# Prologue load order on the sync engine: x blocks, first-group weight chunks and context chunks

A Trainium2 kernel in raw Bass, reviewed for correctness before it was run.

## The reference

~~~python
import numpy as np
import jax
import jax.numpy as jnp
def _softmax(x, axis=-1):
    return jax.nn.softmax(x, axis=axis)
def _gelu(x):
    return jax.nn.gelu(x, approximate=True)
def _silu(x):
    return jax.nn.silu(x)
def _sigmoid(x):
    return jax.nn.sigmoid(x)
def _layernorm(x, axis=-1, eps=1e-05):
    m = jnp.mean(x, axis=axis, keepdims=True)
    v = jnp.var(x, axis=axis, keepdims=True)
    return (x - m) / jnp.sqrt(v + eps)
def _scatter_add(tgt, idx, src, axis=0):
    return tgt.at[idx].add(src)
def _segment_sum(src, seg, n):
    return jax.ops.segment_sum(src, seg, n)
kernel_name = 'mk_xattn_ffn_d1_seqx_r4_aa7a8a'
def setup_inputs(seed: int=0):
    np.random.seed(seed)
    _w = jnp.asarray
    def _rec_inputs():
        import jax
        import jax.numpy as jnp
        _rk = jax.random.key(seed)
        x = -4.161e-06 + 1 * jax.random.normal(jax.random.fold_in(_rk, 1), (4, 512, 512), jnp.float32)
        _lenS = 512 - jax.random.randint(jax.random.fold_in(_rk, 7), (4,), 0, max(1, 512 // 4) + 1, jnp.int32)
        _lenS2 = 512 - jax.random.randint(jax.random.fold_in(_rk, 8), (4,), 0, max(1, 512 // 4) + 1, jnp.int32)
        _ctx_2048P = jax.random.normal(jax.random.fold_in(_rk, 11), (4, 16, 512), jnp.float32)
        _ctx_2048c = jax.random.dirichlet(jax.random.fold_in(_rk, 511), 0.3 * jnp.ones((16,), jnp.float32), (4, 512))
        _ctx_2048t = jnp.einsum('bsk,bkd->bsd', _ctx_2048c, _ctx_2048P)
        _ctx_2048t = _ctx_2048t * jax.lax.rsqrt(jnp.mean(jnp.square(_ctx_2048t)) + 1e-12) * 0.953939
        ctx_2048 = -0.000192764 + 0.999654 * (_ctx_2048t + 0.3 * jax.random.normal(jax.random.fold_in(_rk, 611), (4, 512, 512), jnp.float32))
        return (x, ctx_2048)
    x, ctx_2048 = _rec_inputs()
    def _L0_xattn_setup():
        import jax, jax.numpy as jnp
        import numpy as np
        FP8_MAX = 448.0
        EPS = 1e-05
        def _fp8_roundtrip(x):
            return x.astype(jnp.float8_e4m3fn).astype(jnp.float32)
        def _div_clamp_fp8(x, scale):
            y = jnp.clip(x.astype(jnp.float32) / scale, -FP8_MAX, FP8_MAX)
            y = y.astype(jnp.bfloat16).astype(jnp.float32)
            return _fp8_roundtrip(y)
        def _ln(x, w, b):
            mu = jnp.mean(x, axis=-1, keepdims=True)
            var = jnp.mean(jnp.square(x - mu), axis=-1, keepdims=True)
            return (x - mu) * jax.lax.rsqrt(var + EPS) * w + b
        def _fp8_linear_pertensor(x, wq, w_scale, in_scale):
            xq = _div_clamp_fp8(x, in_scale)
            return jnp.einsum('bsi,oi->bso', xq * in_scale, wq) * w_scale
        def _gqa(q, k, v):
            scale = 1.0 / np.sqrt(q.shape[-1])
            scores = jnp.einsum('bsghd,btgd->bghst', q, k) * scale
            p = jax.nn.softmax(scores, axis=-1)
            return jnp.einsum('bghst,btgd->bsghd', p, v)
        key = jax.random.key(seed)
        ks = jax.random.split(key, 8)
        B, S, SC, H, NH, G, D = (2, 512, 128, 512, 16, 8, 128)
        def qw(k, out_f, in_f):
            w = jax.random.normal(k, (out_f, in_f), jnp.float32) * 0.02
            sc = jnp.max(jnp.abs(w)) / FP8_MAX
            return (_fp8_roundtrip(w / sc), sc.astype(jnp.float32))
        wq, wq_s = qw(ks[0], NH * D, H)
        wqx, wqx_s = qw(ks[1], NH * D, H)
        wk, wk_s = qw(ks[2], G * D, H)
        wv, wv_s = qw(ks[3], G * D, H)
        wproj, wp_s = qw(ks[4], H, 2 * NH * D)
        return {'hidden_states': jax.random.normal(ks[5], (B, S, H), jnp.float32), 'cond': jax.random.normal(ks[6], (B, SC, H), jnp.float32), 'ln_w': jnp.ones((H,), jnp.float32), 'ln_b': jnp.zeros((H,), jnp.float32), 'wq': wq, 'wq_scale': wq_s, 'q_in_scale': jnp.full((H,), 0.05, jnp.float32), 'wqx': wqx, 'wqx_scale': wqx_s, 'qx_in_scale': jnp.full((H,), 0.05, jnp.float32), 'wk': wk, 'wk_scale': wk_s, 'k_in_scale': jnp.full((H,), 0.05, jnp.float32), 'wv': wv, 'wv_scale': wv_s, 'v_in_scale': jnp.full((H,), 0.05, jnp.float32), 'w_kv_x': jax.random.normal(ks[7], (2 * G * D, H), jnp.float32) * 0.02, 'qln_w': jnp.ones((D,), jnp.float32), 'qln_b': jnp.zeros((D,), jnp.float32), 'kln_w': jnp.ones((D,), jnp.float32), 'kln_b': jnp.zeros((D,), jnp.float32), 'qxln_w': jnp.ones((D,), jnp.float32), 'qxln_b': jnp.zeros((D,), jnp.float32), 'kxln_w': jnp.ones((D,), jnp.float32), 'kxln_b': jnp.zeros((D,), jnp.float32), 'wproj': wproj, 'proj_w_scale': wp_s, 'proj_in_scale': jnp.asarray(0.05, jnp.float32), 'proj_smooth': jnp.full((2 * NH * D,), 0.05, jnp.float32)}
    _L0_xattn_all = _L0_xattn_setup()
    _L0_xattn_in = {k: v for k, v in _L0_xattn_all.items() if k in ('ln_w', 'ln_b', 'wq', 'wq_scale', 'q_in_scale', 'wqx', 'wqx_scale', 'qx_in_scale', 'wk', 'wk_scale', 'k_in_scale', 'wv', 'wv_scale', 'v_in_scale', 'w_kv_x', 'qln_w', 'qln_b', 'kln_w', 'kln_b', 'qxln_w', 'qxln_b', 'kxln_w', 'kxln_b', 'wproj', 'proj_w_scale', 'proj_in_scale', 'proj_smooth')}
    del _L0_xattn_all
    def _L0_ffn_setup():
        import jax, jax.numpy as jnp
        import numpy as np
        DIM = 512
        HID = 1408
        ZERO_POINT = 128.0
        def _qlinear(x, wq, scale):
            W = (wq.astype(jnp.float32) - ZERO_POINT) * scale[:, None]
            return jnp.einsum('bsd,hd->bsh', x, W)
        key = jax.random.key(seed)
        ks = jax.random.split(key, 7)
        B, S = (4, 512)
        sg = jax.random.uniform(ks[1], (HID,)) * (0.02 / np.sqrt(DIM)) + 0.0001
        su = jax.random.uniform(ks[3], (HID,)) * (0.02 / np.sqrt(DIM)) + 0.0001
        sd = jax.random.uniform(ks[5], (DIM,)) * (0.02 / np.sqrt(HID)) + 0.0001
        return {'x': jax.random.normal(ks[0], (B, S, DIM), dtype=jnp.float32), 'wq_gate': jax.random.randint(ks[2], (HID, DIM), 0, 64, dtype=jnp.int32), 's_gate': sg, 'wq_up': jax.random.randint(ks[4], (HID, DIM), 0, 64, dtype=jnp.int32), 's_up': su, 'wq_down': jax.random.randint(ks[6], (DIM, HID), 0, 64, dtype=jnp.int32), 's_down': sd}
    _L0_ffn_all = _L0_ffn_setup()
    _L0_ffn_in = {k: v for k, v in _L0_ffn_all.items() if k in ('wq_gate', 's_gate', 'wq_up', 's_up', 'wq_down', 's_down')}
    del _L0_ffn_all
    return {'x': x, 'ctx_2048': ctx_2048, 'L0_xattn_ln_w': _L0_xattn_in['ln_w'], 'L0_xattn_ln_b': _L0_xattn_in['ln_b'], 'L0_xattn_wq': _L0_xattn_in['wq'], 'L0_xattn_wq_scale': _L0_xattn_in['wq_scale'], 'L0_xattn_q_in_scale': _L0_xattn_in['q_in_scale'], 'L0_xattn_wqx': _L0_xattn_in['wqx'], 'L0_xattn_wqx_scale': _L0_xattn_in['wqx_scale'], 'L0_xattn_qx_in_scale': _L0_xattn_in['qx_in_scale'], 'L0_xattn_wk': _L0_xattn_in['wk'], 'L0_xattn_wk_scale': _L0_xattn_in['wk_scale'], 'L0_xattn_k_in_scale': _L0_xattn_in['k_in_scale'], 'L0_xattn_wv': _L0_xattn_in['wv'], 'L0_xattn_wv_scale': _L0_xattn_in['wv_scale'], 'L0_xattn_v_in_scale': _L0_xattn_in['v_in_scale'], 'L0_xattn_w_kv_x': _L0_xattn_in['w_kv_x'], 'L0_xattn_qln_w': _L0_xattn_in['qln_w'], 'L0_xattn_qln_b': _L0_xattn_in['qln_b'], 'L0_xattn_kln_w': _L0_xattn_in['kln_w'], 'L0_xattn_kln_b': _L0_xattn_in['kln_b'], 'L0_xattn_qxln_w': _L0_xattn_in['qxln_w'], 'L0_xattn_qxln_b': _L0_xattn_in['qxln_b'], 'L0_xattn_kxln_w': _L0_xattn_in['kxln_w'], 'L0_xattn_kxln_b': _L0_xattn_in['kxln_b'], 'L0_xattn_wproj': _L0_xattn_in['wproj'], 'L0_xattn_proj_w_scale': _L0_xattn_in['proj_w_scale'], 'L0_xattn_proj_in_scale': _L0_xattn_in['proj_in_scale'], 'L0_xattn_proj_smooth': _L0_xattn_in['proj_smooth'], 'L0_ffn_wq_gate': _L0_ffn_in['wq_gate'], 'L0_ffn_s_gate': _L0_ffn_in['s_gate'], 'L0_ffn_wq_up': _L0_ffn_in['wq_up'], 'L0_ffn_s_up': _L0_ffn_in['s_up'], 'L0_ffn_wq_down': _L0_ffn_in['wq_down'], 'L0_ffn_s_down': _L0_ffn_in['s_down']}
def reference(x, ctx_2048, L0_xattn_ln_w, L0_xattn_ln_b, L0_xattn_wq, L0_xattn_wq_scale, L0_xattn_q_in_scale, L0_xattn_wqx, L0_xattn_wqx_scale, L0_xattn_qx_in_scale, L0_xattn_wk, L0_xattn_wk_scale, L0_xattn_k_in_scale, L0_xattn_wv, L0_xattn_wv_scale, L0_xattn_v_in_scale, L0_xattn_w_kv_x, L0_xattn_qln_w, L0_xattn_qln_b, L0_xattn_kln_w, L0_xattn_kln_b, L0_xattn_qxln_w, L0_xattn_qxln_b, L0_xattn_kxln_w, L0_xattn_kxln_b, L0_xattn_wproj, L0_xattn_proj_w_scale, L0_xattn_proj_in_scale, L0_xattn_proj_smooth, L0_ffn_wq_gate, L0_ffn_s_gate, L0_ffn_wq_up, L0_ffn_s_up, L0_ffn_wq_down, L0_ffn_s_down):
    import jax
    import jax.numpy as jnp
    def _L0_xattn_ref(hidden_states, cond, ln_w, ln_b, wq, wq_scale, q_in_scale, wqx, wqx_scale, qx_in_scale, wk, wk_scale, k_in_scale, wv, wv_scale, v_in_scale, w_kv_x, qln_w, qln_b, kln_w, kln_b, qxln_w, qxln_b, kxln_w, kxln_b, wproj, proj_w_scale, proj_in_scale, proj_smooth):
        import jax, jax.numpy as jnp
        import numpy as np
        FP8_MAX = 448.0
        EPS = 1e-05
        def _fp8_roundtrip(x):
            return x.astype(jnp.float8_e4m3fn).astype(jnp.float32)
        def _div_clamp_fp8(x, scale):
            y = jnp.clip(x.astype(jnp.float32) / scale, -FP8_MAX, FP8_MAX)
            y = y.astype(jnp.bfloat16).astype(jnp.float32)
            return _fp8_roundtrip(y)
        def _ln(x, w, b):
            mu = jnp.mean(x, axis=-1, keepdims=True)
            var = jnp.mean(jnp.square(x - mu), axis=-1, keepdims=True)
            return (x - mu) * jax.lax.rsqrt(var + EPS) * w + b
        def _fp8_linear_pertensor(x, wq, w_scale, in_scale):
            xq = _div_clamp_fp8(x, in_scale)
            return jnp.einsum('bsi,oi->bso', xq * in_scale, wq) * w_scale
        def _gqa(q, k, v):
            scale = 1.0 / np.sqrt(q.shape[-1])
            scores = jnp.einsum('bsghd,btgd->bghst', q, k) * scale
            p = jax.nn.softmax(scores, axis=-1)
            return jnp.einsum('bghst,btgd->bsghd', p, v)
        b, s, _ = hidden_states.shape
        sc = cond.shape[1]
        d = qln_w.shape[0]
        nh = wq.shape[0] // d
        g = wk.shape[0] // d
        hpg = nh // g
        ln_out = _ln(hidden_states, ln_w, ln_b)
        q = _fp8_linear_pertensor(ln_out, wq, wq_scale, q_in_scale).reshape(b, s, g, hpg, d)
        q = _ln(q, qln_w, qln_b)
        k = _fp8_linear_pertensor(ln_out, wk, wk_scale, k_in_scale).reshape(b, s, g, d)
        k = _ln(k, kln_w, kln_b)
        v = _fp8_linear_pertensor(ln_out, wv, wv_scale, v_in_scale).reshape(b, s, g, d)
        core = _gqa(q, k, v).reshape(b, s, nh * d)
        qx = _fp8_linear_pertensor(ln_out, wqx, wqx_scale, qx_in_scale).reshape(b, s, g, hpg, d)
        qx = _ln(qx, qxln_w, qxln_b)
        kvx = jnp.einsum('bsi,oi->bso', cond, w_kv_x)
        kx, vx = jnp.split(kvx, 2, axis=-1)
        kx = _ln(kx.reshape(b, sc, g, d), kxln_w, kxln_b)
        vx = vx.reshape(b, sc, g, d)
        xout = _gqa(qx, kx, vx).reshape(b, s, nh * d)
        cat = jnp.concatenate([core, xout], axis=-1)
        catq = _div_clamp_fp8(cat, proj_smooth)
        return jnp.einsum('bsi,oi->bso', catq, wproj) * (proj_in_scale * proj_w_scale)
    def _L0_ffn_ref(x, wq_gate, s_gate, wq_up, s_up, wq_down, s_down):
        import jax, jax.numpy as jnp
        import numpy as np
        DIM = 512
        HID = 1408
        ZERO_POINT = 128.0
        def _qlinear(x, wq, scale):
            W = (wq.astype(jnp.float32) - ZERO_POINT) * scale[:, None]
            return jnp.einsum('bsd,hd->bsh', x, W)
        gate = _qlinear(x, wq_gate, s_gate)
        gate = jax.nn.silu(gate)
        up = _qlinear(x, wq_up, s_up)
        return _qlinear(gate * up, wq_down, s_down)
    x = x + _L0_xattn_ref(_layernorm(x, axis=-1), ctx_2048, L0_xattn_ln_w, L0_xattn_ln_b, L0_xattn_wq, L0_xattn_wq_scale, L0_xattn_q_in_scale, L0_xattn_wqx, L0_xattn_wqx_scale, L0_xattn_qx_in_scale, L0_xattn_wk, L0_xattn_wk_scale, L0_xattn_k_in_scale, L0_xattn_wv, L0_xattn_wv_scale, L0_xattn_v_in_scale, L0_xattn_w_kv_x, L0_xattn_qln_w, L0_xattn_qln_b, L0_xattn_kln_w, L0_xattn_kln_b, L0_xattn_qxln_w, L0_xattn_qxln_b, L0_xattn_kxln_w, L0_xattn_kxln_b, L0_xattn_wproj, L0_xattn_proj_w_scale, L0_xattn_proj_in_scale, L0_xattn_proj_smooth)
    x = x + _L0_ffn_ref(_layernorm(x, axis=-1), L0_ffn_wq_gate, L0_ffn_s_gate, L0_ffn_wq_up, L0_ffn_s_up, L0_ffn_wq_down, L0_ffn_s_down)
    return x
_drawn_inputs = setup_inputs
def setup_inputs(seed=0):
    import zlib
    import numpy as np
    out = dict(_drawn_inputs(seed))
    spreads = {'L0_xattn_ln_w': (1.0, 0.6),
     'L0_xattn_ln_b': (0.0, 0.1),
     'L0_xattn_q_in_scale': (0.05000000074505806, 0.6),
     'L0_xattn_qx_in_scale': (0.05000000074505806, 0.6),
     'L0_xattn_k_in_scale': (0.05000000074505806, 0.6),
     'L0_xattn_v_in_scale': (0.05000000074505806, 0.6),
     'L0_xattn_qln_w': (1.0, 0.6),
     'L0_xattn_qln_b': (0.0, 0.8),
     'L0_xattn_kln_w': (1.0, 0.6),
     'L0_xattn_kln_b': (0.0, 0.8),
     'L0_xattn_qxln_w': (1.0, 0.6),
     'L0_xattn_qxln_b': (0.0, 0.692),
     'L0_xattn_kxln_w': (1.0, 0.6),
     'L0_xattn_kxln_b': (0.0, 0.8),
     'L0_xattn_proj_smooth': (0.05000000074505806, 0.2)}
    factors = {'L0_ffn_s_up': 2.936, 'L0_ffn_s_down': 3.076}
    for name, (base, spread) in spreads.items():
        noise = np.random.default_rng([zlib.crc32(name.encode()), seed]).standard_normal(out[name].shape)
        drawn = base * np.exp(spread * noise) if base else spread * noise
        out[name] = jnp.asarray(drawn.astype(out[name].dtype))
    for name, factor in factors.items():
        out[name] = (out[name] * factor).astype(out[name].dtype)
    return out
~~~

## The kernel before

This version passed the check below.

Parts that the change does not touch are left out, as marked.

~~~python
from contextlib import ExitStack
import numpy as np
import concourse.bass as bass
from concourse import mybir
F32 = mybir.dt.float32
BF16 = mybir.dt.bfloat16
I16 = mybir.dt.int16
I32 = mybir.dt.int32
ALU = mybir.AluOpType
ACT = mybir.ActivationFunctionType
AX_X = mybir.AxisListType.X
P = 128
B, T, DM = 4, 512, 512
NTOK = B * T
G, D = 8, 128
HPG = 2
NH = G * HPG
CH = DM // P
TT = T // P
HID = 1408
HC = HID // P
SETS = 4
GW = 8 * D
STAGE_SIZE = 4 * DM
HEADS = 2 * HPG
UNITS = HEADS * TT
TILES = 2 * TT
EPS = 1e-5
FP8_MAX = 448.0
EXPONENT = 0x7F80
MIN_BINADE = 2.0 ** -6
KEEP4 = 24.0
FREE = 1
W_FREE = 2
Z_FREE = 2 * 2
COLS = {}
# ... lines 37 to 40 left out
NCOLS = sum(n for _, n in COLS.values())
def block_kernel(nc, x, ctx_t, w_group, w_proj, w_gate, w_up, w_down, cols, s_down, out):
    x_tiles = x.rearrange("(b t p) d -> b p t d", b=B, p=P)
    out_tiles = out.rearrange("(b t p) d -> b t p d", b=B, p=P)
    ctx_chunks = ctx_t.rearrange("(c p) t -> c p t", p=P)
    wg_chunks = w_group.rearrange("g (c p) n -> g c p n", p=P)
    heads_dram = nc.dram_tensor("quantised_heads", (B, G, P, HEADS * T), BF16, kind="Internal").ap()
    stack = ExitStack()
    with stack:
        def sb(name, shape, dt):
            return stack.enter_context(nc.sbuf_tensor(name, shape, dt))
        def psum(name):
            return stack.enter_context(nc.psum_tensor(name, [P, 512], F32))
        def sem(name):
            return stack.enter_context(nc.semaphore(name))
# ... lines 56 to 101 left out
        PART, PAR = CH * GW, 2 * CH * GW
# ... lines 103 to 120 left out
        mag4 = carve([2, SETS * T], BF16)
        sum4 = carve([2, SETS * T], BF16)
        ctx_raw = carve([NTOK], F32)
        rscale = mag4[:, 0, 0:2 * SETS * CH].bitcast(F32)
        carve = Carve(local)
        qk_hi = carve([2, 2, 3, T], BF16)
        qk_lo = carve([2, 2, 3, T], BF16)
        v_hi = carve([2, 2, TT, D], BF16)
        v_lo = carve([2, 2, TT, D], BF16)
        pt_hi = carve([2, TT, T], BF16)
        pt_lo = carve([2, TT, T], BF16)
        heads = carve([HEADS, T], BF16)
        y = carve([2, T], BF16)
        mag = carve([T], BF16)
        summed = carve([T], BF16)
        p_exp = carve([2, T], F32)
        p_norm = carve([2, T], F32)
        sq = carve([3 * D], F32)
        qn = carve([2, 3 * D], F32)
        qk_full = carve([3 * D], F32)
        carve = Carve(local)
        x1 = carve([2 * TT * DM], F32)
        z3 = carve([TT, DM], F32)
        y_out = carve([2, DM], F32)
        sdown = carve([DM], F32)
        h_hi = carve([HC, T], BF16)
        h_lo = carve([HC, T], BF16)
        zt_hi = carve([CH, T], BF16)
        zt_lo = carve([CH, T], BF16)
        ps_s = [psum(f"ps_s{i}") for i in range(2)]
        ps_pt = [psum(f"ps_pt{i}") for i in range(2)]
        ps_pj = [psum(f"ps_pj{i}") for i in range(2)]
        ps_qt = psum("ps_qt")
        ps_o = psum("ps_o")
        ps_up = [ps_qt, ps_o]
        EARLY_BANKS = [*ps_pj, ps_qt]
        def raw(c):
            return w_raw[:, bass.ds((c % 2) * GW, GW)]
        waited_act = sem("waited_act")
        waited_dve = sem("waited_dve")
        cols_in = sem("cols_in")
        ident_zero = sem("ident_zero")
        ones_set = sem("ones_set")
        const_ready = sem("const_ready")
        scales_ready = sem("scales_ready")
        x_loaded = sem("x_loaded")
        ctx_loaded = sem("ctx_loaded")
        ctx_hi_done = sem("ctx_hi_done")
        ctx_lo_done = sem("ctx_lo_done")
        ln_step = sem("ln_step")
        ln_var = sem("ln_var")
        ln_rstd = sem("ln_rstd")
        ln_z = sem("ln_z")
        zt_done = sem("zt_done")
        y4_done = sem("y4_done")
        quant_step = sem("quant_step")
        xq_even = sem("xq_even")
        xq_odd = sem("xq_odd")
        w_loaded = sem("w_loaded")
        w_step = sem("w_step")
        w_centred = sem("w_centred")
        w_scaled = sem("w_scaled")
        w_hi_done = sem("w_hi_done")
        w_ready = sem("w_ready")
        proj_done = sem("proj_done")
        sq_done = sem("sq_done")
        vhi_done = sem("vhi_done")
        vlo_done = sem("vlo_done")
        red_done = sem("red_done")
        var_done = sem("var_done")
        rstd_done = sem("rstd_done")
        qn_done = sem("qn_done")
        qt_done = sem("qt_done")
        full_done = sem("full_done")
        qklo_done = sem("qklo_done")
        s_done = sem("s_done")
        max_done = sem("max_done")
        exp_done = sem("exp_done")
        rsum_done = sem("rsum_done")
        norm_done = sem("norm_done")
        pt_done = sem("pt_done")
        pthi_done = sem("pthi_done")
        ptlo_done = sem("ptlo_done")
        pv_done = sem("pv_done")
        y_done = sem("y_done")
        heads_done = sem("heads_done")
        heads_stored = sem("heads_stored")
        stage_loaded = [sem(f"stage_loaded{i}") for i in range(2)]
        stage_done = sem("stage_done")
        early_done = sem("early_done")
        sdown_in = sem("sdown_in")
        heads_back = sem("heads_back")
        x_back = sem("x_back")
        pj_done = sem("pj_done")
        x1_done = sem("x1_done")
        z3t_done = sem("z3t_done")
        zthi_done = sem("zthi_done")
        ztlo_done = sem("ztlo_done")
        gate_done = sem("gate_done")
        up_done = sem("up_done")
        silu_done = sem("silu_done")
        hid_done = sem("hid_done")
        hhi_done = sem("hhi_done")
        hlo_done = sem("hlo_done")
        down_done = sem("down_done")
        scaled_done = sem("scaled_done")
        out_ready = sem("out_ready")
        out_stored = [sem(f"out_stored{i}") for i in range(2)]
        LN_STEPS = 2 * TT
        QUANT_STEPS = 4
        EARLY_ROW = G * HEADS - PAR // DM
        EARLY_PIECES = (G * HEADS - EARLY_ROW) // (GW // DM)
        ROWS = STAGE_SIZE // DM
        PROJ_PIECES = EARLY_ROW // ROWS
        N_STAGE = PROJ_PIECES + 2 * CH + -(-HC // ROWS)
        SLOTS = B * UNITS
        GROUP_TILES = B * TILES
        GROUP_HEADS = B * HEADS
        MAX_LAG, EXP_LAG, SUM_LAG, NORM_LAG = 1, 1, 2, 2
        TURN_LAG, HI_LAG, LO_LAG = 3, 4, 4
        PV_LAG, Y_LAG, QUANT_LAG, STORE_LAG = 6, 9, 10, 11
        SQ_LAG, VAR_LAG, QN_LAG = 1, 1, 2
        QT_LAG, QK_LAG, REST_LAG = 5, 6, 6
        PREP_FIRST, PREP_STEP = 4, 10
        SUMS_LAG, CENTRE_LAG, SCALE_LAG, W_HI_LAG, W_LO_LAG = 2, 2, 3, 4, 5
        TAIL = 4 + STORE_LAG
        EARLY_SLOTS = [2 + 5 * n for n in range(EARLY_PIECES)]
        CONVERT_LAG = 3
        STAGE_SLOTS = [SLOTS - UNITS + 2 + 2 * n for n in range(PROJ_PIECES)]
        STAGE_SLOTS += [SLOTS + CONVERT_LAG + n for n in range(TAIL - CONVERT_LAG - 3)]
        CONVERT_SLOTS = [slot + CONVERT_LAG for slot in STAGE_SLOTS]
        HEADS_SLOT = STORE_LAG + SLOTS - UNITS
        EARLY_TILES, EARLY_FIRST = 3, SLOTS + 3
        EARLY_STEP = -(-EARLY_TILES * G * HEADS // (SLOTS + TAIL - EARLY_FIRST))
        def slots(last):
            return range(SLOTS + (TAIL if last else 0))
        def unit_at(slot, lag, first):
            u = slot - lag
            return [u] if u < SLOTS and (u >= 0 or not first) else []
        def head_at(slot, lag, first):
            u = slot - lag - (TT - 1)
            return [u // TT] if u % TT == 0 and u < SLOTS and (u >= 0 or not first) else []
        def tile_at(slot, lag, first, last):
            k, odd = divmod(slot - lag - 1, 2)
            n = GROUP_TILES - TILES if last else GROUP_TILES
            return [k] if not odd and k < n and (k >= 0 or not first) else []
        def prep_at(slot, lag, last):
            return [c for c in range(CH) if PREP_FIRST + PREP_STEP * c + lag == slot and not last]
        def tile_place(k):
            return (k // TILES + 1) % 2, k % TILES
        def stage_pieces(wp_d, wg_d, wu_d, wd_d):
            pieces = []
            v = wp_d.rearrange("(f p) n -> p f n", p=P)
            for r in range(0, EARLY_ROW, ROWS):
                pieces.append((v[:, r:r + ROWS], wp[:, r:r + ROWS], 0.0))
            for k, src in enumerate((wg_d, wu_d)):
                v = src.rearrange("(c p) n -> p c n", p=P)
                for c in range(CH):
                    pieces.append((v[:, c:c + 1], wgu[:, c:c + 1, k * HID:(k + 1) * HID], -128.0))
            v = wd_d.rearrange("(c p) n -> p c n", p=P)
            for r in range(0, HC, ROWS):
                rows = slice(r, min(r + ROWS, HC))
                pieces.append((v[:, rows], wd[:, rows], -128.0))
            return pieces
        def early_piece(n):
            r = EARLY_ROW + n * (GW // DM)
            rows = slice(r, r + GW // DM)
            return w_proj.rearrange("(f p) n -> p f n", p=P)[:, rows], wp[:, rows]
        block = stack.enter_context(nc.Block())
        @block.sync
        def _(sp):
            for first in (x_loaded, w_loaded, heads_stored, *out_stored):
                sp.sem_inc(first, 16 * FREE)
            sp.dma_start(col[:], cols).then_inc(cols_in, 16)
            def load_x(b):
                sp.wait_ge(x_loaded, 16 * (b + FREE))
                sp.wait_ge(ln_z, 2 * b - 3 + Z_FREE)
                x_dst = local[:, bass.ds((b % 2) * (2 * TT * DM), 2 * TT * DM)].bitcast(F32)
                sp.dma_start(x_dst.rearrange("p (t d) -> p t d", t=TT),
                             x_tiles[bass.ds(b, 1)].rearrange("o p t d -> (o p) t d")).then_inc(x_loaded, 16)
            def load_chunks(b):
                sp.wait_ge(w_loaded, 16 * (b + FREE))
                sp.wait_ge(w_ready, b - 1 + W_FREE)
                sp.dma_start(raw(b), wg_chunks[0, bass.ds(b, 1)].rearrange("o p n -> (o p) n")).then_inc(w_loaded, 16)
                sp.wait_ge(ctx_lo_done, b + FREE)
                sp.dma_start(ctx_raw[:], ctx_chunks[bass.ds(b, 1)].rearrange("o p t -> (o p) t")).then_inc(ctx_loaded, 16)
            load_x(0)
            load_chunks(0)
            with sp.Fori(1, B) as b:
                load_x(b)
                load_chunks(b)
            def stage_load(n):
                src, dst, _ = pieces[n]
                if n >= 2:
                    sp.wait_ge(stage_done, n - 1)
                rows, width = src.shape[1], src.shape[2]
                view = stage[:, n % 2, 0:rows * width].bitcast(src.dtype)
                sp.dma_start(view.rearrange("p (r w) -> p r w", w=width), src).then_inc(stage_loaded[n % 2], 16)
            pieces = stage_pieces(w_proj, w_gate, w_up, w_down)
            def group(g, first, last):
                for slot in slots(last):
                    for c in prep_at(slot, -PREP_FIRST, last):
                        sp.wait_ge(w_loaded, 16 * (CH * g + CH + c + FREE))
                        sp.wait_ge(w_ready, CH * g + CH + c - 1 + W_FREE)
                        src = wg_chunks[bass.ds(g + 1, 1), c].rearrange("o p n -> (o p) n")
                        sp.dma_start(raw(c), src).then_inc(w_loaded, 16)
                    for H in head_at(slot, STORE_LAG, first):
                        if H % HEADS == HEADS - 1:
                            sp.wait_ge(heads_done, GROUP_HEADS * g + H + 1)
                            dst = heads_dram[H // HEADS % B, bass.ds(g + H // GROUP_HEADS, 1)]
                            sp.dma_start(dst.rearrange("o p n -> (o p) n"), heads.rearrange("p h t -> p (h t)"))\
                                .then_inc(heads_stored, 16)
                    if last and slot in EARLY_SLOTS:
                        n = EARLY_SLOTS.index(slot)
                        if n == 0:
                            sp.wait_ge(w_ready, CH * G + W_FREE)
                        sp.wait_ge(w_loaded, 16 * (CH * G + n + FREE))
                        if n >= 2:
                            sp.wait_ge(early_done, n - 1)
                        src, dst = early_piece(n)
                        sp.dma_start(raw(n).rearrange("p (r w) -> p r w", w=DM), src).then_inc(w_loaded, 16)
                    if last and slot in STAGE_SLOTS:
                        if slot == STAGE_SLOTS[0]:
                            sp.wait_ge(proj_done, GROUP_TILES * G)
                        stage_load(STAGE_SLOTS.index(slot))
                    if last and slot == HEADS_SLOT:
                        sp.wait_ge(heads_stored, 16 * (B * (G - 1) + 1 + FREE))
                        sp.dma_start(heads_in.rearrange("p g h t -> p g (h t)"),
                                     heads_dram[0].rearrange("g p n -> p g n")).then_inc(heads_back, 16)
                        sp.dma_start(x_res[:], x_tiles[0]).then_inc(x_back, 16)
            group(0, True, False)
            with sp.Fori(1, G - 1) as g:
                group(g, False, False)
            group(G - 1, False, True)
            for n in range(len(STAGE_SLOTS), N_STAGE):
                stage_load(n)
            sp.wait_ge(heads_done, B * HEADS * G)
            sp.dma_start(sdown[:], s_down).then_inc(sdown_in, 16)
            def store(b, tt):
                sp.wait_ge(out_ready, TT * b + tt + 1)
                dst = out_tiles[b, tt] if isinstance(b, int) else out_tiles[bass.ds(b, 1), tt].rearrange("o p d -> (o p) d")
                sp.dma_start(dst, y_out[:, tt % 2]).then_inc(out_stored[tt % 2], 16)
            sp.wait_ge(heads_stored, 16 * (B * G + FREE))
            with sp.Fori(1, B) as b:
                sp.wait_ge(pj_done, TT * b)
                sp.dma_start(heads_in.rearrange("p g h t -> p g (h t)"),
                             heads_dram[bass.ds(b, 1)].rearrange("o g p n -> p (o g) n")).then_inc(heads_back, 16)
                sp.wait_ge(x1_done, TT * b)
                sp.dma_start(x_res[:], x_tiles[bass.ds(b, 1)].rearrange("o p t d -> (o p) t d")).then_inc(x_back, 16)
                for tt in range(TT):
                    store(b - 1, tt)
            for tt in range(TT):
                store(B - 1, tt)
            for stored in out_stored:
                sp.wait_ge(stored, 16 * (B * TT // 2 + FREE))
        @block.tensor
        def _(pe):
            mm, tr = nc.tensor.matmul, nc.tensor.transpose
            pe.wait_ge(const_ready, 1)
            with pe.Fori(0, B) as b:
                pe.wait_ge(ln_z, 2 * b + 2 + Z_FREE)
                for c in range(CH):
                    if c >= 2:
                        pe.wait_ge(y4_done, CH * b + c - 1)
                    for tt in range(TT):
                        last = tr(ps_pt[c % 2][:, tt * P:(tt + 1) * P], z2[:, tt, c * P:(c + 1) * P], ident[:])
                    last.then_inc(zt_done, 1)
            def w_at(par, part, c, at, n):
                start = part * PART + c * GW + at
                return w_bf[:, bass.ds(par * PAR, PAR)][:, start:start + n]
            def project(b, i, half, par, t):
                c0 = i % TT
                tok = slice(b * T + c0 * P, b * T + (c0 + 1) * P)
                dst = ps_pj[i % 2]
                if half == 0 and not (isinstance(t, int) and t < 2):
                    pe.wait_ge(qn_done, t - 1)
                cross = i >= TT
                jobs = []
                if not cross:
                    jobs.append((0, 256, [(xq[:, 0, c, tok], c, part) for c in range(CH) for part in range(2)]))
                    jobs.append((256, 128, [(xq[:, 2, c, tok], c, part) for c in range(CH) for part in range(2)]))
                    jobs.append((384, 128, [(xq[:, 3, c, tok], c, part) for c in range(CH) for part in range(2)]))
                else:
                    jobs.append((0, 256, [(xq[:, 1, c, tok], c, part) for c in range(CH) for part in range(2)]))
                    jobs.append((256, 256, [(ctx_hi[:, c, tok], c, part) for c in range(CH) for part in range(2)] +
                                           [(ctx_lo[:, c, tok], c, 0) for c in range(CH)]))
                for at, n, terms in (jobs[:1] if half == 0 else jobs[1:]):
                    for k, (lhs, c, part) in enumerate(terms):
                        last = mm(dst[:, at:at + n], lhs, w_at(par, part, c, cross * 512 + at, n),
                                  start=(k == 0), stop=(k == len(terms) - 1))
                if half == 1:
                    last.then_inc(proj_done, 1)
            def out_matmul(bank, tt, f):
                last = mm(bank[:], heads_in[:, f // HEADS, f % HEADS, tt * P:(tt + 1) * P], wp[:, f],
                          start=(f == 0), stop=(f == G * HEADS - 1))
                if f == G * HEADS - 1:
                    last.then_inc(pj_done, 1)
            def turn_qk(i, t):
                pe.wait_ge(qn_done, t + 1)
                pe.wait_ge(full_done, t)
                for h in range(3):
                    last = tr(ps_qt[:, h * D:(h + 1) * D], qn[:, i % 2, h * D:(h + 1) * D], ident[:])
                last.then_inc(qt_done, 1)
            pe.wait_ge(w_ready, CH + W_FREE)
            pe.wait_ge(xq_even, CH // 2)
            pe.wait_ge(xq_odd, CH // 2 + FREE)
            for i in range(TILES):
                if i == TT:
                    pe.wait_ge(ctx_lo_done, CH + FREE)
                for half in range(2):
                    project(0, i, half, 0, i)
                if i >= 1:
                    turn_qk(i - 1, i - 1)
            turn_qk(TILES - 1, TILES - 1)
            pe.wait_ge(xq_even, B * CH // 2)
            pe.wait_ge(xq_odd, B * CH // 2 + FREE)
            def group(g, first, last):
                for slot in slots(last):
                    for u in unit_at(slot, PV_LAG + TT - 1, first):
                        H, tc = u // TT, u % TT
                        b, head = H // HEADS, H % HEADS
                        cross = head // HPG
                        if tc == 0:
                            pe.wait_ge(ptlo_done, SLOTS * g + TT * (H + 1))
                            pe.wait_ge(y_done, GROUP_HEADS * g + H + FREE)
                        vh, vl = v_hi[:, b % 2, cross, tc], v_lo[:, b % 2, cross, tc]
                        ph, pl = pt_hi[:, H % 2, tc], pt_lo[:, H % 2, tc]
                        mm(ps_o[:], vh, ph, start=(tc == 0), stop=False)
                        mm(ps_o[:], vh, pl, start=False, stop=False)
                        last_mm = mm(ps_o[:], vl, ph, start=False, stop=(tc == TT - 1))
                        if tc == TT - 1:
                            last_mm.then_inc(pv_done, 1)
                    for k in tile_at(slot, QT_LAG, first, last):
                        turn_qk(tile_place(k)[1], GROUP_TILES * g + TILES + k)
                    k, half = slot // 2, slot % 2
                    if k < (GROUP_TILES - TILES if last else GROUP_TILES):
                        b, i = k // TILES, k % TILES
                        if k == GROUP_TILES - TILES and half == 0:
                            pe.wait_ge(w_ready, CH * g + 2 * CH + W_FREE)
                        project((b + 1) % B, i, half, (g + 1) % 2 if b == B - 1 else g % 2, GROUP_TILES * g + TILES + k)
                    if last and slot >= EARLY_FIRST:
                        if slot == EARLY_FIRST:
                            pe.wait_ge(early_done, EARLY_PIECES)
                            pe.wait_ge(stage_done, PROJ_PIECES)
                            pe.wait_ge(heads_back, 16)
                            pe.wait_ge(full_done, GROUP_TILES * G)
                            pe.wait_ge(qn_done, GROUP_TILES * G)
                        at = EARLY_STEP * (slot - EARLY_FIRST)
                        for n in range(at, min(at + EARLY_STEP, EARLY_TILES * G * HEADS)):
                            out_matmul(EARLY_BANKS[n // (G * HEADS)], n // (G * HEADS), n % (G * HEADS))
                    for u in unit_at(slot, 0, first):
                        b, head, qt = u // UNITS, u // TT % HEADS, u % TT
                        cross, hh = head // HPG, head % HPG
                        if u % (UNITS // 2) == 0:
                            pe.wait_ge(qklo_done, TILES * (B * g + b) + TT * (1 + cross))
                        if not first or u >= 2:
                            pe.wait_ge(exp_done, SLOTS * g + u - 1)
                        qs = slice(qt * P, (qt + 1) * P)
                        q_h, q_l = qk_hi[:, b % 2, cross, hh, qs], qk_lo[:, b % 2, cross, hh, qs]
                        k_h, k_l = qk_hi[:, b % 2, cross, 2], qk_lo[:, b % 2, cross, 2]
                        mm(ps_s[u % 2][:], q_h, k_h, start=True, stop=False)
                        mm(ps_s[u % 2][:], q_h, k_l, start=False, stop=False)
                        mm(ps_s[u % 2][:], q_l, k_h, start=False, stop=True).then_inc(s_done, 1)
                    for u in unit_at(slot, TURN_LAG, first):
                        pe.wait_ge(norm_done, SLOTS * g + u + 1)
                        if not first or u >= 2:
                            pe.wait_ge(ptlo_done, SLOTS * g + u - 1)
                        for tc in range(TT):
                            last_tr = tr(ps_pt[u % 2][:, tc * P:(tc + 1) * P], p_norm[:, u % 2, tc * P:(tc + 1) * P],
                                         ident[:])
                        last_tr.then_inc(pt_done, 1)
            group(0, True, False)
            with pe.Fori(1, G - 1) as g:
                group(g, False, False)
            group(G - 1, False, True)
# ... lines 496 to 538 left out
            gate_up(0)
            with pe.Fori(1, B) as b:
                out_projection(b)
                down(b - 1, True)
# ... lines 543 to 546 left out
        def _(act):
            a = nc.scalar.activation
            act.sem_inc(y_done, FREE)
            def weight_hi(par, c, count):
                act.wait_ge(w_scaled, count)
                act.sem_inc(waited_act, 1)
                a(w_bf[:, bass.ds(par * PAR + c * GW, GW)], raw(c), ACT.Copy).then_inc(w_hi_done, 1)
            act.wait_ge(scales_ready, 1)
            def scale_chunk(b, c):
# ... lines 556 to 563 left out
            def ctx_part(b):
                act.wait_ge(ctx_loaded, 16 * (b + 1))
                act.sem_inc(waited_act, 1)
                a(ctx_hi[:, bass.ds(b, 1)].rearrange("p o t -> p (o t)"), ctx_raw[:], ACT.Copy).then_inc(ctx_hi_done, 1)
            with act.Fori(0, B - 1) as b:
                scale_chunk(b, 0)
                weight_hi(0, b, b + 1)
# ... lines 571 to 602 left out
            qk_part(0, TILES - 1, TILES - 1)
            act.wait_ge(xq_odd, B * CH // 2 + FREE)
            act.wait_ge(xq_even, B * CH // 2)
            def convert(n):
                src, dst, offset = stage_pieces(w_proj, w_gate, w_up, w_down)[n]
                act.wait_ge(stage_loaded[n % 2], 16 * (n // 2 + 1))
                rows, width = src.shape[1], src.shape[2]
                raw = stage[:, n % 2, 0:rows * width].bitcast(src.dtype).rearrange("p (r w) -> p r w", w=width)
                a(dst, raw, ACT.Copy, bias=offset).then_inc(stage_done, 1)
            def group(g, first, last):
                for slot in slots(last):
# ... lines 614 to 627 left out
                    for H in head_at(slot, Y_LAG, first):
# ... lines 629 to 632 left out
                        column = HEADS * (g + H // GROUP_HEADS) + H % HEADS
                        a(y[:, H % 2], ps_o[:], ACT.Copy, scale=rsmooth[:, bass.ds(column, 1)]).then_inc(y_done, 1)
                    for c in prep_at(slot, W_HI_LAG, last):
                        weight_hi((g + 1) % 2, c, CH * g + CH + c + 1)
# ... lines 637 to 642 left out
                    if last and slot - CONVERT_LAG in EARLY_SLOTS:
                        n = EARLY_SLOTS.index(slot - CONVERT_LAG)
                        act.wait_ge(w_loaded, 16 * (CH * G + n + 1 + FREE))
                        src, dst = early_piece(n)
                        a(dst, raw(n).rearrange("p (r w) -> p r w", w=DM), ACT.Copy).then_inc(early_done, 1)
                    if last and slot in CONVERT_SLOTS:
                        convert(CONVERT_SLOTS.index(slot))
            group(0, True, False)
            with act.Fori(1, G - 1) as g:
                group(g, False, False)
            group(G - 1, False, True)
            for n in range(len(CONVERT_SLOTS), N_STAGE):
                convert(n)
            def finish(b):
# ... lines 657 to 670 left out
                h_part(HC - 1)
            with act.Fori(0, B) as b:
                finish(b)
        @block.gpsimd
        def _(pool):
# ... lines 676 to 683 left out
            def by_head(c):
                return raw(c).rearrange("p (k d) -> p k d", k=8)
            def weight_centre(c, count):
                pool.wait_ge(w_step, 2 * count)
                tt_(by_head(c), by_head(c), spread_cols(w_mean[:]), ALU.subtract).then_inc(w_centred, 1)
            def weight_scale(c, count):
                pool.wait_ge(w_centred, count)
                tt_(by_head(c), by_head(c), spread_cols(wscale[:, bass.ds(8 * c, 8)]), ALU.mult).then_inc(w_scaled, 1)
            def power(n):
                pool.wait_ge(ln_var, n + 1)
# ... lines 694 to 696 left out
            def odd_chunk(b, c):
                pool.wait_ge(quant_step, QUANT_STEPS * (CH * b + c + 1))
                tt_(xq[:, :, c, bass.ds(b * T, T)], sum4[:, 1].rearrange("p (s t) -> p s t", t=T),
                    mag4[:, 1].rearrange("p (s t) -> p s t", t=T), ALU.subtract).then_inc(xq_odd, 1)
            pool.sem_inc(xq_odd, FREE)
            def prepare_weights(b):
                weight_centre(b, b + 1)
                weight_scale(b, b + 1)
            def rests(b):
                pool.wait_ge(w_hi_done, b + 1)
                tt_(w_bf[:, bass.ds(b * GW + PART, GW)], raw(b), w_bf[:, bass.ds(b * GW, GW)], ALU.subtract)\
                    .then_inc(w_ready, 1)
                pool.wait_ge(ctx_hi_done, b + 1)
                tt_(ctx_lo[:, bass.ds(b, 1)].rearrange("p o t -> p (o t)"), ctx_raw[:],
                    ctx_hi[:, bass.ds(b, 1)].rearrange("p o t -> p (o t)"), ALU.subtract).then_inc(ctx_lo_done, 1)
            power(0)
            power(1)
            prepare_weights(0)
            with pool.Fori(0, B - 1) as b:
                power(2 * b + 2)
                prepare_weights(b + 1)
# ... lines 718 to 751 left out
            group(0, True, False)
            with pool.Fori(1, G - 1) as g:
                group(g, False, False)
            group(G - 1, False, True)
            with pool.Fori(0, B) as b:
                power(2 * B + b)
                for m in range(HC):
# ... lines 759 to 761 left out
        def _(dve):
            v = nc.vector
            dve.sem_inc(w_ready, W_FREE)
            dve.sem_inc(ln_z, Z_FREE)
            dve.sem_inc(ctx_lo_done, FREE)
            v.memset(centre[:], 1.0 / D).then_inc(ones_set, 1)
            dve.wait_ge(ones_set, 1)
# ... lines 769 to 787 left out
            def weight_sums(c, count):
                dve.wait_ge(w_loaded, 16 * (count + FREE))
                v.tensor_reduce(w_sum[:], raw(c).rearrange("p (k d) -> p k d", k=8), AX_X, ALU.add).then_inc(w_step, 1)
                dve.wait_ge(w_step, 2 * count - 1)
                v.tensor_tensor(w_mean[:], w_sum[:], centre[:], ALU.mult).then_inc(w_step, 1)
            def weight_lo(par, c, count):
                dve.wait_ge(w_hi_done, count)
                hi = w_bf[:, bass.ds(par * PAR + c * GW, GW)]
                lo = w_bf[:, bass.ds(par * PAR + c * GW + PART, GW)]
                v.tensor_tensor(lo, raw(c), hi, ALU.subtract).then_inc(w_ready, 1)
            def ln_stats(src):
                for tt in range(TT):
# ... lines 800 to 829 left out
            def x_at(b):
                xb = local[:, bass.ds((b % 2) * (2 * TT * DM), 2 * TT * DM)].bitcast(F32)
                return lambda tt: xb[:, tt * DM:(tt + 1) * DM]
            def z1_at(tt):
                return z1[:, tt]
            def quantise_chunk(b, c, own=False):
                n = CH * b + c
                dve.wait_ge(y4_done, n + 1)
                def free():
                    if c % 2:
                        dve.wait_ge(xq_odd, CH // 2 * b + c // 2 + FREE)
                quantise(n, y4[:, c % 2], mag4[:, c % 2], sum4[:, c % 2], free)
                if own or c % 2 == 0:
                    dve.wait_ge(quant_step, QUANT_STEPS * (n + 1))
                    v.tensor_tensor(xq[:, :, c, bass.ds(b * T, T)], sum4[:, c % 2].rearrange("p (s t) -> p s t", t=T),
                                    mag4[:, c % 2].rearrange("p (s t) -> p s t", t=T), ALU.subtract)\
                        .then_inc(xq_odd if c % 2 else xq_even, 1)
            dve.wait_ge(x_loaded, 16 * (1 + FREE))
            layer_norm(0, x_at(0), z1)
            dve.wait_ge(ln_z, 1 + Z_FREE)
            layer_norm(1, z1_at, z2)
            weight_sums(0, 1)
            with dve.Fori(0, B - 1) as b:
                n = 2 * b + 2
                dve.wait_ge(x_loaded, 16 * (b + 2 + FREE))
                dve.sem_inc(waited_dve, 1)
                ln_stats(x_at(b + 1))
# ... lines 857 to 899 left out
            def group(g, first, last):
                for slot in slots(last):
# ... lines 902 to 907 left out
                    for H in head_at(slot, QUANT_LAG, first):
                        head = H % HEADS
                        dve.wait_ge(y_done, GROUP_HEADS * g + H + 1 + FREE)
                        def stored():
                            if head == 0:
                                dve.wait_ge(heads_stored, 16 * (B * g + H // HEADS + FREE))
                        n = B * CH + GROUP_HEADS * g + H
                        quantise(n, y[:, H % 2], mag, summed)
# ... lines 916 to 935 left out
            group(0, True, False)
            with dve.Fori(1, G - 1) as g:
                group(g, False, False)
            group(G - 1, False, True)
            def x1_at(b, tt):
                if isinstance(b, int):
                    at = (b % 2) * TT * DM + tt * DM
                    return x1[:, at:at + DM]
                return x1[:, bass.ds((b % 2) * (TT * DM) + tt * DM, DM)]
            def residual(b, banks):
                dve.wait_ge(x_back, 16 * (b + 1))
# ... lines 947 to 953 left out
            def output(b):
                dve.wait_ge(sdown_in, 16)
                for tt in range(TT):
                    dve.wait_ge(down_done, TT * b + tt + 1)
                    v.tensor_tensor(scaled[:, tt % 2], ps_s[tt % 2][:], sdown[:], ALU.mult).then_inc(scaled_done, 1)
                    dve.wait_ge(scaled_done, TT * b + tt + 1)
                    dve.wait_ge(out_stored[tt % 2], 16 * (TT // 2 * b + tt // 2 + FREE))
                    v.tensor_tensor(y_out[:, tt % 2], scaled[:, tt % 2], x1_at(b, tt), ALU.add).then_inc(out_ready, 1)
            def hidden(b):
# ... lines 963 to 975 left out
            hidden(0)
            with dve.Fori(1, B) as b:
                residual(b, ps_s * 2)
                output(b - 1)
                hidden(b)
            output(B - 1)
def kernel(**inputs):
    import concourse.bacc as bacc
    from concourse.bass_utils import run_bass_kernel_spmd
    a = {k: np.asarray(v) for k, v in inputs.items()}
# ... lines 986 to 1020 left out
    args = [nc.dram_tensor(n, v.shape, mybir.dt.from_np(v.dtype), kind="ExternalInput").ap() for n, v in arrays.items()]
    out = nc.dram_tensor("out", (NTOK, DM), F32, kind="ExternalOutput").ap()
# ... lines 1023 to 1026 left out
~~~

## The change

The prologue loads four x blocks, four chunks of group 0's weights and four context chunks from one in-order queue. The context chunk has only one buffer, so its wait on `ctx_lo_done` held back the next x block and weight chunk, which are needed sooner. The version splits `load_chunks` into `load_weights` and `load_ctx` and issues each context chunk after the next block's x and weights. The waits inside each load stay as they were.

~~~diff
--- before.py
+++ after.py
@@ -297,19 +297,22 @@
                 sp.wait_ge(ln_z, 2 * b - 3 + Z_FREE)
                 x_dst = local[:, bass.ds((b % 2) * (2 * TT * DM), 2 * TT * DM)].bitcast(F32)
                 sp.dma_start(x_dst.rearrange("p (t d) -> p t d", t=TT),
                              x_tiles[bass.ds(b, 1)].rearrange("o p t d -> (o p) t d")).then_inc(x_loaded, 16)
-            def load_chunks(b):
-                sp.wait_ge(w_loaded, 16 * (b + FREE))
-                sp.wait_ge(w_ready, b - 1 + W_FREE)
-                sp.dma_start(raw(b), wg_chunks[0, bass.ds(b, 1)].rearrange("o p n -> (o p) n")).then_inc(w_loaded, 16)
-                sp.wait_ge(ctx_lo_done, b + FREE)
-                sp.dma_start(ctx_raw[:], ctx_chunks[bass.ds(b, 1)].rearrange("o p t -> (o p) t")).then_inc(ctx_loaded, 16)
+            def load_weights(c):
+                sp.wait_ge(w_loaded, 16 * (c + FREE))
+                sp.wait_ge(w_ready, c - 1 + W_FREE)
+                sp.dma_start(raw(c), wg_chunks[0, bass.ds(c, 1)].rearrange("o p n -> (o p) n")).then_inc(w_loaded, 16)
+            def load_ctx(c):
+                sp.wait_ge(ctx_lo_done, c + FREE)
+                sp.dma_start(ctx_raw[:], ctx_chunks[bass.ds(c, 1)].rearrange("o p t -> (o p) t")).then_inc(ctx_loaded, 16)
             load_x(0)
-            load_chunks(0)
-            with sp.Fori(1, B) as b:
-                load_x(b)
-                load_chunks(b)
+            load_weights(0)
+            with sp.Fori(0, B - 1) as b:
+                load_x(b + 1)
+                load_weights(b + 1)
+                load_ctx(b)
+            load_ctx(B - 1)
             def stage_load(n):
                 src, dst, _ = pieces[n]
                 if n >= 2:
                     sp.wait_ge(stage_done, n - 1)
~~~

## The check

The check is the build for the chip, then a run in the instruction-level simulator with its race detector on. The run must end, and the outputs must be finite and agree with the reference within bounds. The ways it can end:

A. it passes
B. a data race: two accesses to the same memory (SBUF, PSUM or DRAM) that nothing orders, a PSUM bank conflict among them
C. a semaphore race: a wait that different increments can meet, or an increment or clear that is not ordered with a wait and can change what the wait sees
D. deadlock or hang: instructions wait on each other for ever, whether the build finds the cycle, the simulator stops, or the run times out
E. NaN or inf turns up in an output or on the way
F. wrong values: finite, but they differ from the reference by more than the check allows
G. a read of memory that was never written or still holds another tile's data, or an access out of bounds
H. the build refuses the kernel: no space, an operand or instruction that the hardware rules do not allow, or a check of the builder such as low-precision accumulation
I. the chip stops the program with an error

## The review, before the run

**Trip counts.** `load_x(0)` and `load_weights(0)` stand before the loop. `sp.Fori(0, B - 1)` gives b = 0, 1, 2, so x and weights 1, 2, 3 and context 0, 1, 2 are loaded there. `load_ctx(B - 1)` adds context 3. Each kind gets four loads, in index order, as before. Totals of `x_loaded`, `w_loaded` and `ctx_loaded` do not change, so the later `16 * (CH * g + CH + c + FREE)` waits still hold.

**Deadlock, the main risk.** The context load for b now sits behind the waits of x and weights b+1.
- b = 0: `load_x(1)` wants `ln_z` >= 3 and `load_weights(1)` wants `w_ready` >= 2. DVE's opening increments give 4 and 2. `load_ctx(0)` wants `ctx_lo_done` >= 1, also an opening increment. Only DMA completions remain, so trip 0 depends on no compute.
- b = 1: `load_x(2)` wants `ln_z` >= 5, block 0's first layer norm, which DVE does before its loop. `load_weights(2)` wants `w_ready` >= 3, the first half of `rests(0)`. That needs `w_hi_done` >= 1. Pool gets there through `power(2)` and `prepare_weights(1)`, which use x 1 and weights 1, loaded in trip 0. If ScalarE stops in `ctx_part(0)` meanwhile, context 0 was also issued in trip 0.
- b = 2: `ln_z` >= 7 is the first layer norm of block 1. `w_ready` >= 4 is `rests(1)`, from x 2, weights 2 and at most context 1, all issued by the end of trip 1.
- Last: `load_ctx(3)` wants `ctx_lo_done` >= 4, that is `rests(2)`, which uses context 2.

No load waits on work that needs a later load. Pool also asks for weights b+1 in `prepare_weights(b + 1)` before the context work of `rests(b)`, so the new order follows its consumer.

**Ordering that is lost.** Formerly x and weights b+1 also came after `ctx_lo_done` >= b + 1. Each buffer must now stand on its own wait.
- x halves in `local`: x b+1 overwrites x b-1. `ln_z` >= 2b + 3 is 4 + 2(b-1) + 1, the end of the first layer norm of b-1. The second norm reads `z1`, not x. That one increment covers a whole norm is confirmed by `dve.wait_ge(ln_z, 1 + Z_FREE)` and PE's `2 * b + 2 + Z_FREE`.
- `raw(b + 1)` overwrites chunk b-1. Its last reader is the subtract in `rests(b-1)`, which increments `w_ready`; ScalarE's read is covered by the `w_hi_done` wait before it.
- `w_mean`: Pool runs `weight_centre(b)` before `rests(b-1)`, and `weight_scale` waits on `w_centred`. The kept `w_ready` wait therefore still puts DVE's sums for b+1 behind it for b >= 1. For b = 0 neither order had help from the sync engine.
- `ctx_raw`: `load_ctx` waits for `ctx_lo_done` >= c + 1, after both ScalarE's and Pool's reads of chunk c-1. The Trainium skill's "DMA: Bandwidth & Descriptors" says one queue does not order two DMAs, so this wait matters, and it is kept.

**Semaphore races.** Each x and weight load still waits for the previous completion on its semaphore. `ctx_loaded` is serialised through `ctx_hi_done` and `ctx_lo_done`. No two DMAs on one of these semaphores are in flight together.

**Hand-over to group 0.** The prologue still ends in `load_ctx(B - 1)`. PE waits for `ctx_lo_done` >= `CH + FREE` before cross projections, so context chunks cannot be read early, and later buffers sharing `ctx_raw`'s bytes follow through PE's score matmuls.

**Build, shapes, numerics.** Offsets such as `b + 1` are already used by `x_at(b + 1)`, `prepare_weights(b + 1)` and `bass.ds(g + 1, 1)`. Indices stay in 0..3. Shapes, dtypes and arithmetic are untouched, so values should match.

**Least trusted place:** `load_x(b + 1)` at b = 1, whose overwrite of x 0 is now held back only by `ln_z` >= 5; the omitted layer-norm body must not put that increment before its last x read. The omitted middles of the ScalarE, Pool and DVE loops are second, but the lines shown fix what each trip needs.

Chances: A 91%, B 3%, C 1%, D 3%, E 0.3%, F 0.7%, G 0.3%, H 0.5%, I 0.2%.

Forecast: A

## The result

The version passed the check.

## Why

The change only moves three kinds of load within one in-order stream. It holds because each load keeps its own waits, and no load was moved behind work that needs it.

**Counts.** `with sp.Fori(0, B - 1) as b` gives b = 0, 1, 2. With `load_x(0)` and `load_weights(0)` before it and `load_ctx(B - 1)` after it, each kind is loaded four times, in index order. Without the last call, Pool could raise `ctx_lo_done` only to 4. PE's `pe.wait_ge(ctx_lo_done, CH + FREE)` asks for 5, a count that would never come (not run).

**No wait cycle.** In the sync stream, `load_ctx(b)` now follows `load_weights(b + 1)`, which waits for `w_ready` >= b + 2.
- At b = 0 the value needed is 2, and `dve.sem_inc(w_ready, W_FREE)` supplies it.
- At b = 1 it is 3, given by the first half of `rests(0)`. That half stands before the `ctx_hi_done` wait.
- At b = 2 it is 4, given by the first half of `rests(1)`. It can need the second half of `rests(0)`, hence context 0, issued in trip 0.
- `load_ctx(3)` needs `ctx_lo_done` >= 4, the end of `rests(2)`. Context 2 was issued in trip 2.

The x waits need `ln_z` of 3, 5 and 7. DVE's opening increment gives 4; 5 comes with the first norm of block 0, and 7 with the first norm of block 1, after both norms of block 0.

The dangerous neighbour is to put all four context loads after the loop. `load_weights(3)` would stand first in the sync stream and `load_ctx(0)` behind it. In Pool's stream `rests(0)` comes first and `rests(1)` behind it, taking the calls in the order of their counts. `load_weights(3)` would then wait for `rests(1)`, `rests(1)` for the second half of `rests(0)`, and that half for context 0: a deadlock (not run).

**`ctx_raw`.** It is one buffer. `sp.wait_ge(ctx_lo_done, c + FREE)` holds chunk c until Pool has subtracted chunk c-1. Pool itself waited for ScalarE through `pool.wait_ge(ctx_hi_done, b + 1)`. Both printed readers are therefore finished. Without that wait, the new chunk could overwrite bytes still being read (not run).

**Ordering that was dropped.** x b+1 and weights b+1 used to stand behind `ctx_lo_done` >= b + 1 as well. In the printed code they did not need it.
- The weight buffer has its own `sp.wait_ge(w_ready, c - 1 + W_FREE)`, which covers the last printed reader of chunk c-2, the subtract in `rests`.
- The x half has `sp.wait_ge(ln_z, 2 * b - 3 + Z_FREE)`, the end of the first norm of block b-2. The second norm, as printed for block 0, reads `z1`.

**Semaphores.** `sp.wait_ge(w_loaded, 16 * (c + FREE))` and its x counterpart let one load at a time count on each semaphore. The next context load waits for work that consumed the previous one.

**What the evidence does not settle.** The layer-norm body, the calls of `rests` in Pool's loop, most of DVE's loop and the placing of `ctx_raw` are left out. The pass shows that no fault the check looks for arose there. It does not show which line provides the order, nor whether the new order saves time.

## On a chip

No run on a chip is shown. "DMA: Bandwidth & Descriptors" says that a queue does not order the completion of its DMAs and that only the full semaphore count means the data has landed; the x and weight loads keep their waits in multiples of 16, ScalarE waits for the full count of `ctx_loaded`, and all three keep their release waits, so as printed they do not lean on queue order. The same page asks that a DMA semaphore be 0 at its first DMA use; in both versions `sp.sem_inc(first, 16 * FREE)` raises `x_loaded` and `w_loaded` to 16 before that, and no run shown settles what a chip does with it. Whether the chip's timing exposes a missing order in the parts left out is open.

## The review in hindsight

The forecast was right. The deciding step was to count each moved wait with its opening increments: "b = 2: `ln_z` >= 7 is the first layer norm of block 1. `w_ready` >= 4 is `rests(1)`, from x 2, weights 2 and at most context 1". With the bullets for the other trips, this shows, as far as the printed lines go, that no deferred context load stands behind a wait for work that consumes it. The second useful step was to list the order that the old sequence gave for free, under "Ordering that is lost", and to give each buffer its own remaining wait.

One sentence goes further than the print: "later buffers sharing `ctx_raw`'s bytes follow through PE's score matmuls". The base from which `ctx_raw` is carved is in lines left out, so neither the sharing nor that chain can be read off. It does not change the result, because context 3 was the last prologue load in both versions. The call of `rests(b)` is not printed either, but its place after `prepare_weights(b + 1)` can be worked out: no call of `rests` stands between `prepare_weights(0)` and Pool's loop, and the loop body opens with `power(2 * b + 2)` and `prepare_weights(b + 1)`.

## What to carry to other kernels

When loads are reordered within one in-order queue, write down for each moved load every wait that now stands before it, and trace whether any of those waits needs that load's data, with numbers and opening increments, for every trip. Then list the waits that no longer stand before the loads moved forward, and check that each buffer is still protected by its own release wait. The DMA skill page says position in a queue does not order DMA completions, so use a semaphore wait: on the earlier DMA's full completion count, or on work that itself waited for that count.
